# A change to a kernel

A Trainium2 kernel in Tile for eight cores. Each change is traced through the code before it is run; then its result is given, and at the end why.

## The reference

~~~python
import numpy as np
import jax
import jax.numpy as jnp
def _softmax(x, axis=-1):
    return jax.nn.softmax(x, axis=axis)
def _gelu(x):
    return jax.nn.gelu(x, approximate=True)
def _silu(x):
    return jax.nn.silu(x)
def _sigmoid(x):
    return jax.nn.sigmoid(x)
def _layernorm(x, axis=-1, eps=1e-05):
    m = jnp.mean(x, axis=axis, keepdims=True)
    v = jnp.var(x, axis=axis, keepdims=True)
    return (x - m) / jnp.sqrt(v + eps)
def _scatter_add(tgt, idx, src, axis=0):
    return tgt.at[idx].add(src)
def _segment_sum(src, seg, n):
    return jax.ops.segment_sum(src, seg, n)
kernel_name = 'mk_adj_preln_d4_adj_r2_ef943c'
def setup_float32(seed: int=0):
    np.random.seed(seed)
    _w = jnp.asarray
    def _rec_inputs():
        import jax
        import jax.numpy as jnp
        _gk = jax.random.key(0)
        x = -0.000929 + 1 * jax.random.normal(jax.random.fold_in(_gk, 1), (8192, 64), jnp.float32)
        _a = jax.random.bernoulli(jax.random.fold_in(_gk, 2), 0.000488281, (8192, 8192))
        _a = jnp.logical_or(_a, jnp.eye(8192, dtype=bool))
        _af = _a.astype(jnp.float32)
        _af = _af * jax.random.uniform(jax.random.fold_in(_gk, 3), (8192, 8192), jnp.float32, 0.05, 1)
        adj = _af
        return (x, adj)
    x, adj = _rec_inputs()
    def _L0_gnn_setup():
        import jax, jax.numpy as jnp
        import numpy as np
        P_DROP = 0.1
        key = jax.random.key(0)
        k1, k2, k3 = jax.random.split(key, 3)
        N, D = (8192, 64)
        x = jax.random.normal(k1, (N, D), dtype=jnp.float32)
        adj = jax.random.uniform(k2, (N, N), dtype=jnp.float32)
        u = jax.random.uniform(k3, (N, D), dtype=jnp.float32)
        return {'x': x, 'adj': adj, 'u': u}
    _L0_gnn_all = _L0_gnn_setup()
    _L0_gnn_in = {k: v for k, v in _L0_gnn_all.items() if k in ('u',)}
    del _L0_gnn_all
    def _L1_gnn_setup():
        import jax, jax.numpy as jnp
        import numpy as np
        N, D_IN, D_OUT = (8192, 64, 64)
        AVG_DEG = 32.0
        L2_EPS = 1e-12
        key = jax.random.key(0)
        kx, ka, kw, kb = jax.random.split(key, 4)
        X = jax.random.normal(kx, (N, D_IN), dtype=jnp.float32)
        adj = (jax.random.uniform(ka, (N, N)) < AVG_DEG / N).astype(jnp.float32)
        bound = 1.0 / np.sqrt(2 * D_IN)
        W = jax.random.uniform(kw, (2 * D_IN, D_OUT), dtype=jnp.float32, minval=-bound, maxval=bound)
        b = jax.random.uniform(kb, (D_OUT,), dtype=jnp.float32, minval=-bound, maxval=bound)
        return {'X': X, 'adj': adj, 'W': W, 'b': b}
    _L1_gnn_all = _L1_gnn_setup()
    _L1_gnn_in = {k: v for k, v in _L1_gnn_all.items() if k in ('W', 'b')}
    del _L1_gnn_all
    def _L2_gnn_setup():
        import jax, jax.numpy as jnp
        import numpy as np
        N = 8192
        IN_C = 64
        OUT_C = 64
        key = jax.random.key(0)
        k1, k2, k3 = jax.random.split(key, 3)
        g_data = jax.random.normal(k1, (N, IN_C), dtype=jnp.float32)
        g_adj = jax.random.uniform(k2, (N, N), dtype=jnp.float32)
        bound = 1.44 * np.sqrt(6.0 / (IN_C + OUT_C))
        W = jax.random.uniform(k3, (IN_C, OUT_C), dtype=jnp.float32, minval=-bound, maxval=bound)
        return {'g_data': g_data, 'g_adj': g_adj, 'W': W}
    _L2_gnn_all = _L2_gnn_setup()
    _L2_gnn_in = {k: v for k, v in _L2_gnn_all.items() if k in ('W',)}
    del _L2_gnn_all
    def _L3_gnn_setup():
        import jax, jax.numpy as jnp
        import numpy as np
        N = 8192
        F = 64
        O = 64
        key = jax.random.key(0)
        k1, k2, k3 = jax.random.split(key, 3)
        features = jax.random.normal(k1, (N, F), dtype=jnp.float32)
        adj = jax.random.uniform(k2, (N, N), dtype=jnp.float32)
        W = jax.random.normal(k3, (O, 2 * F), dtype=jnp.float32)
        return {'features': features, 'adj': adj, 'W': W}
    _L3_gnn_all = _L3_gnn_setup()
    _L3_gnn_in = {k: v for k, v in _L3_gnn_all.items() if k in ('W',)}
    del _L3_gnn_all
    return {'x': x, 'adj': adj, 'L0_gnn_u': _L0_gnn_in['u'], 'L1_gnn_W': _L1_gnn_in['W'], 'L1_gnn_b': _L1_gnn_in['b'], 'L2_gnn_W': _L2_gnn_in['W'], 'L3_gnn_W': _L3_gnn_in['W']}
def reference_float32(x, adj, L0_gnn_u, L1_gnn_W, L1_gnn_b, L2_gnn_W, L3_gnn_W):
    import jax
    import jax.numpy as jnp
    def _L0_gnn_ref(x, adj, u):
        import jax, jax.numpy as jnp
        import numpy as np
        P_DROP = 0.1
        keep = (u >= P_DROP).astype(x.dtype)
        x_drop = x * keep / (1.0 - P_DROP)
        return jnp.matmul(adj, x_drop)
    def _L1_gnn_ref(X, adj, W, b):
        import jax, jax.numpy as jnp
        import numpy as np
        N, D_IN, D_OUT = (8192, 64, 64)
        AVG_DEG = 32.0
        L2_EPS = 1e-12
        deg = jnp.clip(jnp.sum(adj, axis=1, keepdims=True) + 1.0, 1.0, None)
        h_neigh = (adj @ X + X) / deg
        concat = jnp.concatenate([X, h_neigh], axis=1)
        z = concat @ W + b
        out = jax.nn.relu(z)
        norm = jnp.linalg.norm(out, axis=1, keepdims=True)
        return out / jnp.maximum(norm, L2_EPS)
    def _L2_gnn_ref(g_data, g_adj, W):
        import jax, jax.numpy as jnp
        import numpy as np
        N = 8192
        IN_C = 64
        OUT_C = 64
        n = g_adj.shape[0]
        a = g_adj + jnp.eye(n, dtype=g_adj.dtype)
        deg = a.sum(axis=1)
        dinv = jnp.where(deg > 0, deg ** (-0.5), 0.0)
        a_norm = dinv[:, None] * a * dinv[None, :]
        out = a_norm @ g_data
        out = out @ W
        return out
    def _L3_gnn_ref(features, adj, W):
        import jax, jax.numpy as jnp
        import numpy as np
        N = 8192
        F = 64
        O = 64
        deg = jnp.sum(adj, axis=1, keepdims=True)
        neigh = adj @ features / (deg + 1.0)
        data = jnp.concatenate([features, neigh], axis=-1)
        return data @ W.T
    h = jnp.maximum(_layernorm(x, axis=-1), 0.0)
    x = x + _L0_gnn_ref(h, adj, L0_gnn_u)
    h = jnp.maximum(_layernorm(x, axis=-1), 0.0)
    x = x + _L1_gnn_ref(h, adj, L1_gnn_W, L1_gnn_b)
    h = jnp.maximum(_layernorm(x, axis=-1), 0.0)
    x = x + _L2_gnn_ref(h, adj, L2_gnn_W)
    h = jnp.maximum(_layernorm(x, axis=-1), 0.0)
    x = x + _L3_gnn_ref(h, adj, L3_gnn_W)
    return x
_drawn_inputs = setup_float32
def setup_float32(seed=0):
    import zlib
    import numpy as np
    out = dict(_drawn_inputs(seed))
    spreads = {}
    factors = {'L1_gnn_b': 4.111}
    for name, (base, spread) in spreads.items():
        noise = np.random.default_rng([zlib.crc32(name.encode()), seed]).standard_normal(out[name].shape)
        drawn = base * np.exp(spread * noise) if base else spread * noise
        out[name] = jnp.asarray(drawn.astype(out[name].dtype))
    for name, factor in factors.items():
        out[name] = (out[name] * factor).astype(out[name].dtype)
    return out
def setup_inputs():
    return {k: jnp.asarray(v).astype(jnp.bfloat16) for k, v in setup_float32(0).items()}
def reference(**inputs):
    out = reference_float32(**{k: v.astype(jnp.float32) for k, v in inputs.items()})
    return jax.tree.map(lambda v: v.astype(jnp.bfloat16), out)
~~~

## The kernel

This version passes the check below.

~~~python
import concourse.tile as tile
from concourse import mybir
from concourse.masks import make_identity
F32 = mybir.dt.float32
BF16 = mybir.dt.bfloat16
ACT = mybir.ActivationFunctionType
ALU = mybir.AluOpType
NP = 4
LN_EPS = 1e-5
L2_EPS = 1e-12
KEEP_T = 0.1
GATHER = "R (g c) f -> S (R c) g f"
TINY = 1e-30
def input_shard_spec():
    rows = ("core_a", "core_b", "hbm")
    return {"x": (rows, None), "adj": (rows, None), "L0_gnn_u": (rows, None)}
def kernel(tc: tile.TileContext, ins: dict, outs: list) -> None:
    nc = tc.nc
    x_d, adj_d, u_d = ins["x"], ins["adj"], ins["L0_gnn_u"]
    w1_d, b1_d, w2_d, w3_d = ins["L1_gnn_W"], ins["L1_gnn_b"], ins["L2_gnn_W"], ins["L3_gnn_W"]
    out_d = outs[0]
    from contextlib import ExitStack
    with ExitStack() as st:
        cst = st.enter_context(tc.sbuf_pool(name="cst", bufs=1))
        big = st.enter_context(tc.sbuf_pool(name="big", bufs=1))
        wk = st.enter_context(tc.sbuf_pool(name="wk", bufs=2))
        st_stage = st.enter_context(ExitStack())
        stage = st_stage.enter_context(tc.sbuf_pool(name="stage", bufs=3))
        ps_t = st.enter_context(tc.psum_pool(name="ps_t", bufs=1))
        ps_y = st.enter_context(tc.psum_pool(name="ps_y", bufs=1))
        ps_z = st.enter_context(tc.psum_pool(name="ps_z", bufs=3))
        E = mybir.EngineType
        st.enter_context(tc.manual_schedule(engines={E.PE, E.DVE, E.Activation, E.SP, E.Pool}))
        xb = cst.tile([128, 2 * NP, 65], BF16, name="xb")
        ub = cst.tile([128, NP, 2, 64], BF16, name="ub")
        rows = "(p q s) f -> q p (s f)"
        nc.gpsimd.memset(xb[:, :, 64:65], 1.0)
        xb_v = xb[:].rearrange("q (p s) f -> q s p f", s=2)
        x_v = x_d[:, :].rearrange("(p q s) f -> q s p f", p=NP, s=2)
        for s in range(2):
            nc.scalar.dma_start(out=xb_v[:, s, :, 0:64], in_=x_v[:, s])
        nc.scalar.dma_start(out=ub[:].rearrange("q p s f -> q p (s f)"), in_=u_d[:, :].rearrange(rows, p=NP, s=2))
        T = [big.tile([128, 32, 256], F32, name=f"T{p}") for p in range(NP)]
        Tb = [t[:].bitcast(BF16).rearrange("k w (i e) -> k w i e", e=2) for t in T]
        h0_all = big.tile([128, 8, NP, 2, 65], BF16, name="h0_all")
        hA = [[big.tile([128, 8, 2, 64], BF16, name=f"hA{l}_{p}") for p in range(NP)] for l in range(3)]
        eps = cst.tile([128, 1], F32, name="eps")
        nc.gpsimd.memset(eps[:], LN_EPS)
        warm = cst.tile([128, 1], F32, name="warm")
        nc.scalar.sqrt(warm[:], eps[:])
        id32 = cst.tile([128, 128], F32, name="id32")
        make_identity(nc, id32[:])
        idb = cst.tile([128, 128], BF16, name="idb")
        nc.gpsimd.tensor_copy(idb[:], id32[:])
        shared = [h0_all[:]] + [t[:] for l in hA for t in l]
        st_cc = st.enter_context(ExitStack())
        cc = st_cc.enter_context(
            tc.collective(replica_groups=[list(range(8))], shared_outs=shared, sems=4 + 3 * NP)
        )
        sem_i = [0]
        def share(dst_tile, dst, src, pat, **sizes):
            s = cc.sems[sem_i[0]]
            sem_i[0] += 1
            inc = cc.remote_dma_broadcast_einops(dst, src, remote_sem=s, repeat=pat, sizes=sizes or None)
            cc.wait_inc(s, inc, acquire=[dst_tile])
        w1b = cst.tile([128, 64], BF16, name="w1b")
        w1a = cst.tile([128, 2, 64], BF16, name="w1a")
        b1 = cst.tile([128, 64], BF16, name="b1")
        nc.gpsimd.memset(w1a[:], 0.0)
        w2s = cst.tile([128, 64], BF16, name="w2s")
        w3n = cst.tile([64, 4, 64], BF16, name="w3n")
        w3b = cst.tile([128, 64], BF16, name="w3b")
        w3a = cst.tile([128, 2, 64], BF16, name="w3a")
        nc.gpsimd.memset(w3a[:], 0.0)
        w_loads = [(w1a[0:64, 0, :], w1_d[0:64, :]), (w1a[64:128, 1, :], w1_d[0:64, :]), (b1[:], b1_d[None, :].broadcast_to([128, 64])), (w3n[:, 0, :], w3_d[:, 0:64]), (w3n[:, 1, :], w3_d[:, 0:64])]
        for hlf in range(2):
            w_loads.append((w1b[64 * hlf:64 * hlf + 64, :], w1_d[64:128, :]))
            w_loads.append((w2s[64 * hlf:64 * hlf + 64, :], w2_d[:, :]))
            w_loads.append((w3n[:, 2 + hlf, :], w3_d[:, 64:128]))
        adj_v = adj_d[:, :].rearrange("(p b i s) (k c) -> p s b k i c", p=NP, b=4, s=2, k=4)
        stages = {}
        def load(c):
            p, t, half = c // 4, (c // 2) % 2, c % 2
            sg = stages[c] = stage.tile([128, 2, 1024], F32, name="sg")
            if c == 15:
                for bb in range(2):
                    for k in (0, 2):
                        nc.sync.dma_start(out=sg[32 * k:32 * k + 32, bb, :].bitcast(BF16), in_=adj_v[p, t, 2 * half + bb, k])
            else:
                for k in range(4):
                    nc.sync.dma_start(
                        out=sg[32 * k:32 * k + 32].bitcast(BF16),
                        in_=adj_v[p, t, 2 * half:2 * half + 2, k].rearrange("b i c -> i b c"),
                    )
            if c >= 2 and w_loads:
                dst, s = w_loads.pop(0)
                nc.sync.dma_start(out=dst, in_=s)
        def load_act(c):
            p, t, half = c // 4, (c // 2) % 2, c % 2
            if c == 15:
                for bb in range(2):
                    for k in (1, 3):
                        nc.scalar.dma_start(out=stages[c][32 * k:32 * k + 32, bb, :].bitcast(BF16), in_=adj_v[p, t, 2 * half + bb, k])
        def tr(c, bb):
            p, t, half = c // 4, (c // 2) % 2, c % 2
            i0 = 128 * t + 32 * (2 * half + bb)
            src = stages[c][:, bb, :].rearrange("q (h w c) -> q w h c", h=2, w=32)
            n = 4 if (c, bb) == (15, 1) else 1
            for k in range(n):
                ws = slice(32 // n * k, 32 // n * (k + 1))
                nc.vector.transpose(T[p][:, ws, i0:i0 + 32], src[:, ws])
        def ln_stats(xs, n):
            bs = wk.tile([128, n, 6], F32, name=f"bs{n}")
            mv = wk.tile([128, n, 2], F32, name=f"mv{n}")
            for k in range(n):
                nc.vector.bn_stats(bs[:, k, :], xs[:, k, :])
            for k in range(n):
                nc.vector.bn_aggr(mv[:, k, :], bs[:, k, :])
            return mv
        def ln_sd(mv, n):
            sd = wk.tile([128, n], F32, name=f"sd{n}")
            nc.scalar.activation(sd[:], mv[:, :, 1], ACT.Sqrt, bias=eps[:, 0:1])
            return sd
        def ln_center(xs, mv, n):
            xm = wk.tile([128, n, 64], F32, name=f"xm{n}")
            nc.vector.tensor_tensor(xm[:], xs, mv[:, :, 0:1].broadcast_to([128, n, 64]), op=ALU.subtract)
            return xm
        def ln_scale(dst, xm, sd, n, scale=None):
            rs = wk.tile([128, n, 1], F32, name=f"rs{n}")
            nc.vector.reciprocal(rs[:, :, 0], sd[:])
            if scale is not None:
                nc.vector.tensor_tensor(rs[:, :, 0], rs[:, :, 0], scale, op=ALU.mult)
            nc.vector.scalar_tensor_tensor(dst, xm[:], 0.0, rs[:].broadcast_to([128, n, 64]), op0=ALU.max, op1=ALU.mult)
        keep = cst.tile([128, 8, 64], F32, name="keep")
        h0 = cst.tile([128, 8, 65], BF16, name="h0")
        nc.gpsimd.memset(h0[:, :, 64:65], 1.0)
        xs_all = cst.tile([128, 2 * NP, 65], F32, name="xs_all")
        xs = [xs_all[:, 2 * p:2 * p + 2, 0:64] for p in range(NP)]
        for c in range(3):
            load(c)
        xb8 = xb[:, :, 0:64]
        mv = ln_stats(xb8, 8)
        sd = ln_sd(mv, 8)
        nc.vector.tensor_scalar(keep[:], ub[:].rearrange("q p s f -> q (p s) f"), KEEP_T, 1.0 / (1.0 - KEEP_T), op0=ALU.is_ge, op1=ALU.mult)
        hx = xs_all[:, :, 0:64]
        nc.vector.tensor_tensor(hx, xb8, mv[:, :, 0:1].broadcast_to([128, 8, 64]), op=ALU.subtract)
        nc.vector.scalar_tensor_tensor(hx, hx, 0.0, keep[:], op0=ALU.max, op1=ALU.mult)
        rs = cst.tile([128, 8, 1], F32, name="rs0")
        nc.vector.reciprocal(rs[:, :, 0], sd[:])
        nc.vector.tensor_tensor(h0[:, :, 0:64], hx, rs[:].broadcast_to([128, 8, 64]), op=ALU.mult)
        share(h0_all[:], h0_all[:].rearrange("k g p e f -> k g (p e f)"), h0[:].rearrange("q k f -> q (k f)"), GATHER, g=8)
        degc = [cst.tile([128, 2], F32, name=f"degc{p}") for p in range(NP)]
        d1 = [xs_all[:, 2 * p:2 * p + 2, 64] for p in range(NP)]
        e2 = [cst.tile([128, 2], F32, name=f"e2{p}") for p in range(NP)]
        dinv = [cst.tile([128, 2], F32, name=f"dinv{p}") for p in range(NP)]
        rdeg = [cst.tile([128, 2], F32, name=f"rdeg{p}") for p in range(NP)]
        ho = [[cst.tile([128, 2, 64], BF16, name=f"ho{l}_{p}") for p in range(NP)] for l in range(3)]
        dg = [cst.tile([128, 2, 128], BF16, name=f"dg{p}") for p in range(NP)]
        sbd = [cst.tile([128, 128], BF16, name=f"sbd{p}") for p in range(NP)]
        c3 = [keep[:, 2 * p:2 * p + 2, :] for p in range(NP)]
        yP = {}
        zP = {}
        v = {}
        def share_h(l, p):
            share(hA[l][p][:], hA[l][p][:].rearrange("k g e f -> k g (e f)"), ho[l][p][:].rearrange("q s f -> q (s f)"), GATHER, g=8)
        def share_tile(p, t):
            share(hA[0][p][:, :, t, :], hA[0][p][:, :, t, :], ho[0][p][:, t, :], GATHER, g=8)
        def y_tile(l, p, half=None):
            key = (l, p, half) if (l, p) == (2, 3) else (l, p)
            if key not in yP:
                tag = "y0" if key == (2, 3, 1) else f"y{p}"
                yP[key] = ps_y.tile([128, 256], F32, name=f"y{p}", tag=tag)
            return yP[key]
        started = set()
        def mm_unit(l, jp, ip, last=False, mid=None, half=None, js=None):
            y = y_tile(l, ip, half)
            lo, hi = (0, 256) if half is None else (128 * half, 128 * half + 128)
            alone = (l, ip) == (2, 3)
            dst = y[:, 0:128] if alone else y[:, lo:hi]
            blocks = [(g, e) for g in range(8) for e in range(2) if js is None or e == js]
            for n, (g, e) in enumerate(blocks):
                if n == 6 and mid is not None:
                    mid()
                s = n % 2
                key = (l, ip, s, half if alone else None)
                first = key not in started
                started.add(key)
                nc.tensor.matmul(
                    dst[64 * s:64 * s + 64, :],
                    hA[l][jp][:, g, e, :],
                    Tb[ip][:, 8 * jp + g, lo:hi, e],
                    start=first,
                    stop=last and n + 2 >= len(blocks),
                    skip_group_check=True,
                )
        def self_unit(l, ip):
            y = y_tile(l, ip)
            for s in range(2):
                assert (l, ip, s, None) in started
                nc.tensor.matmul(
                    y[64 * s:64 * s + 64, 128 * s:128 * s + 128], ho[l][ip][:, s, :], idb[:],
                    start=False, stop=False, skip_group_check=True,
                )
        def rows_t(dst, src, diag):
            pt = ps_t.tile([128, 128], F32, name="pth", tag="tr")
            for s in range(2):
                nc.tensor.matmul(pt[64 * s:64 * s + 64, :], src[:, s, :], diag[s], start=True, stop=True, skip_group_check=True)
            nc.scalar.copy(dst[:], pt[:])
        def col_mm(out, lhsT, rhs, start, stop):
            for h in range(2):
                half = slice(64 * h, 64 * h + 64)
                nc.tensor.matmul(out[half], lhsT[:, half], rhs, start=start, stop=stop, skip_group_check=True)
        def y_copy(l, p):
            ysb = v["ysb", p] = wk.tile([128, 256], BF16, name="ysb")
            y = y_tile(l, p)
            nc.scalar.copy(ysb[:], y[:])
        def z_mm(z, p, w, start):
            for t in range(2):
                col_mm(z[:, t, :], v["ysb", p][:, 128 * t:128 * t + 128], w[:], start and t == 0, True)
        pls = {}
        def l0_mm(p, t):
            if t == 0 or p >= 2:
                pls[p, t] = ps_z.tile([128, 2, 65], F32, name="pl", tag="z")
            else:
                pls[p, t] = pls[p, 0]
            pl = pls[p, t]
            nc.tensor.matmul(pl[:, t, :], idb[:], xb[:, 2 * p + t, :], start=t == 0 or p >= 2, stop=False, skip_group_check=True)
            for w in range(32):
                jp, g = divmod(w, 8)
                for e in range(2):
                    nc.tensor.matmul(
                        pl[:, t, :],
                        Tb[p][:, w, 128 * t:128 * t + 128, e],
                        h0_all[:, g, jp, e, :],
                        start=False,
                        stop=w == 31 and e == 1,
                        skip_group_check=True,
                    )
        def l0_b(p, t, n):
            k = 2 * p + t
            pl = pls[p, t][:, t:t + n, :]
            v["mv", p, t] = mv = ln_stats(pl[:, :, 0:64], n)
            v["sd", p, t] = ln_sd(mv, n)
            if p < 2:
                nc.scalar.copy(xs_all[:, k:k + n, :], pl)
                xm = v["xm", p, t] = wk.tile([128, n, 64], F32, name=f"xm{n}")
                nc.gpsimd.tensor_tensor(xm[:], xs_all[:, k:k + n, 0:64], mv[:, :, 0:1].broadcast_to([128, n, 64]), op=ALU.subtract)
            else:
                v["xm", p, t] = ln_center(pl[:, :, 0:64], mv, n)
                nc.scalar.copy(xs_all[:, k:k + n, :], pl)
        def l0_s(p, t, n):
            ln_scale(ho[0][p][:, t:t + n, :], v["xm", p, t], v["sd", p, t], n)
            if n == 2:
                share_h(0, p)
            else:
                share_tile(p, t)
        sqd = [cst.tile([128, 2], F32, name=f"sqd{p}") for p in range(NP)]
        pos = [cst.tile([128, 2], F32, name=f"pos{p}") for p in range(NP)]
        def l0_c(p):
            g = nc.gpsimd
            g.tensor_scalar(degc[p][:], d1[p], 1.0, None, op0=ALU.max)
            for t in range(2):
                g.tensor_scalar(dg[p][:, t, :], idb[:], degc[p][:, t:t + 1], None, op0=ALU.mult)
            g.tensor_scalar(sqd[p][:], d1[p], TINY, None, op0=ALU.max)
            ec = wk.tile([128, 2], F32, name="ec")
            g.tensor_scalar(ec[:], degc[p][:], L2_EPS, None, op0=ALU.mult)
            g.tensor_tensor(e2[p][:], ec[:], ec[:], op=ALU.mult)
            g.tensor_scalar(pos[p][:], d1[p], 0.0, None, op0=ALU.is_gt)
            nc.scalar.sqrt(sqd[p][:], sqd[p][:])
        def l0_d(p):
            nc.vector.reciprocal(rdeg[p][:], d1[p])
            nc.vector.reciprocal(sqd[p][:], sqd[p][:])
            nc.vector.tensor_tensor(dinv[p][:], sqd[p][:], pos[p][:], op=ALU.mult)
        def l1_t(p):
            rows_t(sbd[p], ho[0][p], [dg[p][:, s, :] for s in range(2)])
        def l1_pre(p):
            l0_c(p)
            l1_t(p)
        def l1_z0(p):
            z = zP[0, p] = ps_z.tile([128, 2, 64], F32, name="z1", tag="z")
            col_mm(z[:].rearrange("q s f -> q (s f)"), sbd[p], w1a[:].rearrange("k s f -> k (s f)"), True, False)
            for t in range(2):
                col_mm(z[:, t, :], dg[p][:, t, :], b1[:], False, False)
        def l1_z(p):
            if p > 0:
                l1_z0(p)
            z_mm(zP[0, p], p, w1b, False)
        def w3_prep():
            pt = ps_t.tile([128, 2, 128], BF16, name="pt", tag="tr")
            for k in range(2):
                nc.tensor.transpose(pt[:, k, 0:64], w3n[:, 2 * k:2 * k + 2, :].rearrange("o h f -> o (h f)"), idb[0:64, 0:64])
            for k in range(2):
                nc.scalar.copy(w3a[64 * k:64 * k + 64, k, :], pt[64 * k:64 * k + 64, 0, 0:64])
            nc.scalar.copy(w3b[:], pt[:, 1, 0:64])
        plan = {}
        def at(c, bb, f, *a):
            plan.setdefault((c, bb), []).append(lambda: f(*a))
        for p in range(NP):
            c = 4 * p
            at(c + 1, 1, l0_mm, p, 0)
            at(c + 3, 1, l0_mm, p, 1)
            if p < 2:
                at(c + 4, 1, l0_b, p, 0, 2)
                at(c + 5, 0, l0_s, p, 0, 2)
                at(c + 6, 1, l1_pre, p)
            elif p == 2:
                at(c + 3, 0, l0_b, p, 0, 1)
                at(c + 3, 1, l0_s, p, 0, 1)
                at(c + 4, 1, l0_b, p, 1, 1)
                at(c + 5, 1, l0_s, p, 1, 1)
                at(c + 6, 1, l1_pre, p)
        u = lambda c, bb, jp, ip: at(c, bb, mm_unit, 0, jp, ip)
        u(6, 0, 0, 0), u(8, 0, 0, 1)
        u(10, 0, 1, 0), u(10, 1, 1, 1)
        for jp in range(2):
            at(11, 0, lambda jp=jp: mm_unit(0, jp, 2, half=0))
            at(12, 0, lambda jp=jp: mm_unit(0, jp, 2, half=1))
        for ip in range(3):
            at(12, 1, lambda ip=ip: mm_unit(0, 2, ip, js=0))
        at(13, 1, lambda: mm_unit(0, 0, 3, half=0))
        at(14, 0, lambda: mm_unit(0, 1, 3, half=0))
        at(14, 0, lambda: mm_unit(0, 2, 3, js=0, half=0))
        at(14, 1, lambda: mm_unit(0, 2, 0, js=1))
        at(15, 0, lambda: mm_unit(0, 2, 1, js=1))
        at(15, 0, lambda: mm_unit(0, 2, 2, js=1))
        at(11, 0, w3_prep)
        for c in range(16):
            for bb in range(2):
                tr(c, bb)
                if bb == 1 and c + 3 < 16:
                    load(c + 3)
                for f in plan.get((c, bb), []):
                    f()
                if bb == 1 and c + 3 < 16:
                    load_act(c + 3)
        l0_b(3, 0, 1)
        l0_s(3, 0, 1)
        l0_b(3, 1, 1)
        l0_s(3, 1, 1)
        mm_unit(0, 2, 3, js=1, half=0)
        mm_unit(0, 0, 3, half=1)
        mm_unit(0, 1, 3, half=1)
        mm_unit(0, 2, 3, half=1)
        self_unit(0, 0)
        l1_z0(0)
        mm_unit(0, 3, 0, js=0)
        for p in range(3):
            l0_d(p)
        l0_c(3)
        l0_d(3)
        st_stage.close()
        wk = st.enter_context(tc.sbuf_pool(name="wk2", bufs=2))
        def l1_r(p):
            o = v["o", p] = wk.tile([128, 2, 64], F32, name="o1")
            for k in range(2):
                nc.scalar.activation(o[:, k, :], zP[0, p][:, k, :], ACT.Relu)
        def l1_a(p):
            o = v["o", p]
            ss = v["ss", p] = wk.tile([128, 2], F32, name="ss")
            jk = wk.tile([128, 2, 64], F32, name="jk")
            for k in range(2):
                nc.vector.scalar_tensor_tensor(jk[:, k, :], o[:, k, :], 0.0, o[:, k, :], op0=ALU.add, op1=ALU.mult, accum_out=ss[:, k:k + 1])
            nc.vector.tensor_tensor(ss[:], ss[:], e2[p][:], op=ALU.max)
        def l1_q(p):
            ss = v["ss", p]
            nc.scalar.sqrt(ss[:], ss[:])
        def l1_b(p):
            o, ss = v["o", p], v["ss", p]
            nc.vector.reciprocal(ss[:], ss[:])
            for k in range(2):
                nc.vector.scalar_tensor_tensor(xs[p][:, k, :], o[:, k, :], ss[:, k:k + 1], xs[p][:, k, :], op0=ALU.mult, op1=ALU.add)
        def ln_a(p):
            v["mv", p] = mv = ln_stats(xs[p], 2)
            v["sd", p] = ln_sd(mv, 2)
        def ln_b(l, p, scale=None):
            if scale is None:
                xm = ln_center(xs[p], v["mv", p], 2)
            else:
                xm = wk.tile([128, 2, 64], F32, name="xm2")
                for k in range(2):
                    nc.vector.tensor_scalar(xm[:, k, :], xs[p][:, k, :], v["mv", p][:, k, 0:1], scale[:, k:k + 1], op0=ALU.subtract, op1=ALU.mult)
            ln_scale(ho[l][p][:], xm, v["sd", p], 2)
            share_h(l, p)
        def l1_n(p):
            ln_b(1, p, dinv[p][:])
        def p0_copy(k):
            ysb = v["ysb0", k] = wk.tile([128, 128], BF16, name="ysbh")
            nc.scalar.copy(ysb[:], y_tile(0, 0)[:, 128 * k:128 * k + 128])
        def p0_z():
            for k in range(2):
                col_mm(zP[0, 0][:, k, :], v["ysb0", k], w1b[:], False, True)
        t0 = lambda name, k, cols: wk.tile([128, cols], F32, name=f"{name}_{k}")
        o0 = [t0("o0", k, 64) for k in range(2)]
        ss0 = [t0("ss0", k, 1) for k in range(2)]
        xm0 = [t0("xm0", k, 64) for k in range(2)]
        mv0 = [t0("mv0", k, 2) for k in range(2)]
        bs0 = [t0("bs0", k, 6) for k in range(2)]
        sd0 = [t0("sd0", k, 1) for k in range(2)]
        x0 = [xs[0][:, k, :] for k in range(2)]
        def p0_acc(k):
            jk = wk.tile([128, 64], F32, name="jk0")
            nc.vector.scalar_tensor_tensor(jk[:], o0[k][:], 0.0, o0[k][:], op0=ALU.add, op1=ALU.mult, accum_out=ss0[k][:])
        def p0_max(k):
            nc.vector.tensor_tensor(ss0[k][:], ss0[k][:], e2[0][:, k:k + 1], op=ALU.max)
            nc.scalar.sqrt(ss0[k][:], ss0[k][:])
        def p0_x(k):
            nc.vector.scalar_tensor_tensor(x0[k], o0[k][:], ss0[k][:], x0[k], op0=ALU.mult, op1=ALU.add)
        def p0_agg(k):
            nc.vector.bn_aggr(mv0[k][:], bs0[k][:])
            nc.scalar.activation(sd0[k][:], mv0[k][:, 1:2], ACT.Sqrt, bias=eps[:, 0:1])
        def p0_cen(k):
            nc.vector.tensor_scalar(xm0[k][:], x0[k], mv0[k][:, 0:1], dinv[0][:, k:k + 1], op0=ALU.subtract, op1=ALU.mult)
        def p0_out(k):
            nc.vector.tensor_scalar(ho[1][0][:, k, :], xm0[k][:], 0.0, sd0[k][:], op0=ALU.max, op1=ALU.mult)
            dst = hA[1][0][:, :, k, :]
            share(dst, dst, ho[1][0][:, k, :], GATHER, g=8)
        mm_unit(0, 3, 0, js=1, last=True)
        for k in range(2):
            p0_copy(k)
        mm_unit(0, 3, 1, js=0, mid=p0_z)
        for k in range(2):
            nc.scalar.activation(o0[k][:], zP[0, 0][:, k, :], ACT.Relu)
        mm_unit(0, 3, 1, js=1, last=True)
        self_unit(0, 1)
        p0_acc(0)
        p0_max(0)
        p0_acc(1)
        p0_max(1)
        nc.vector.reciprocal(ss0[0][:], ss0[0][:])
        p0_x(0)
        nc.vector.reciprocal(ss0[1][:], ss0[1][:])
        nc.vector.bn_stats(bs0[0][:], x0[0])
        p0_x(1)
        p0_agg(0)
        y_copy(0, 1)
        p0_cen(0)
        nc.vector.bn_stats(bs0[1][:], x0[1])
        nc.vector.reciprocal(sd0[0][:], sd0[0][:])
        p0_agg(1)
        p0_out(0)
        p0_cen(1)
        nc.vector.reciprocal(sd0[1][:], sd0[1][:])
        p0_out(1)
        mm_unit(0, 3, 2)
        self_unit(0, 2)
        self_unit(0, 3)
        l1_t(3)
        l1_z(1)
        l1_r(1)
        y_copy(0, 2)
        mm_unit(0, 3, 3, last=True)
        l1_a(1)
        l1_q(1)
        y_copy(0, 3)
        l1_z(2)
        l1_r(2)
        l1_b(1)
        ln_a(1)
        mm_unit(1, 0, 0, js=0)
        mm_unit(1, 0, 1, js=0)
        l1_z(3)
        for p in range(1, NP):
            if p < 3:
                if p == 1:
                    l1_r(3)
                l1_a(p + 1)
                l1_q(p + 1)
            l1_n(p)
            if p < 3:
                l1_b(p + 1)
                ln_a(p + 1)
        def l2_a(p):
            z = zP[1, p]
            for k in range(2):
                nc.vector.scalar_tensor_tensor(xs[p][:, k, :], z[:, 0, k, :], dinv[p][:, k:k + 1], xs[p][:, k, :], op0=ALU.mult, op1=ALU.add)
            ln_a(p)
            ln_b(2, p)
        def l2_c(p):
            v["sbh", p] = wk.tile([128, 128], BF16, name="sbh")
            rows_t(v["sbh", p], ho[2][p], [idb[:]] * 2)
        def l2_d(p):
            z = zP[1, p][:, 1]
            col_mm(z.rearrange("q s f -> q (s f)"), v["sbh", p], w3a[:].rearrange("k s f -> k (s f)"), False, True)
            nc.vector.tensor_tensor(c3[p], z, xs[p], op=ALU.add)
        def l2_z(p):
            zP[1, p] = ps_z.tile([128, 2, 2, 64], F32, name="z2", tag="z")
            z_mm(zP[1, p][:, 0], p, w2s, True)
        for ip in range(2, NP):
            mm_unit(1, 0, ip, js=0)
        for ip in range(NP):
            mm_unit(1, 0, ip, js=1)
        for ip in range(NP):
            mm_unit(1, 1, ip)
        for ip in range(NP):
            mm_unit(1, 2, ip)
            if ip > 0:
                l2_z(ip - 1)
                l2_a(ip - 1)
            if ip > 2:
                l2_d(ip - 3)
            mm_unit(1, 3, ip, last=True)
            self_unit(1, ip)
            y_copy(1, ip)
            if ip > 1:
                l2_c(ip - 2)
        mm_unit(2, 0, 0)
        l2_z(3)
        l2_a(3)
        l2_d(1)
        mm_unit(2, 0, 1)
        mm_unit(2, 0, 2)
        l2_c(2)
        st_cc.close()
        late = st.enter_context(tc.sbuf_pool(name="late", bufs=1))
        xg = [late.tile([64, 8, 2, 128], BF16, name=f"xg{p}") for p in range(NP)]
        cc = st.enter_context(tc.collective(replica_groups=[list(range(8))], shared_outs=[t[:] for t in xg], sems=NP + 1))
        sem_i[0] = 0
        out_v = out_d[:, :].rearrange("(r p q a s) f -> p q r (a s f)", r=8, p=NP, a=2, s=2)
        def l3_z(p):
            zP[2, p] = ps_z.tile([128, 2, 64], F32, name="z3", tag="z")
            z_mm(zP[2, p], p, w3b, True)
        xo = {}
        def l3_x(p, k, z):
            nc.vector.scalar_tensor_tensor(xo[p][:, k, :], z, rdeg[p][:, k:k + 1], c3[p][:, k, :], op0=ALU.mult, op1=ALU.add)
        def l3_store(p):
            nc.sync.dma_start(out=out_v[p], in_=xg[p][:].rearrange("q r a f -> q r (a f)"))
        def l3_a(p):
            xo[p] = wk.tile([128, 2, 64], BF16, name="xo")
            for k in range(2):
                l3_x(p, k, zP[2, p][:, k, :])
            share(xg[p][:], xg[p][:], xo[p][:].rearrange("q s f -> q (s f)"), "R (q a) f -> S q R a f", a=2)
            l3_store(p)
        def tail_c(k):
            ysb = v["ysb", 3, k] = wk.tile([128, 128], BF16, name="ysbh")
            nc.scalar.copy(ysb[:], y_tile(2, 3, k)[:, 0:128])
        def tail_z(k):
            z = ps_z.tile([128, 64], F32, name="zt", tag="z")
            col_mm(z, v["ysb", 3, k], w3b[:], True, True)
            l3_x(3, k, z[:])
            part = xg[3][:, :, :, 64 * k:64 * k + 64]
            share(part, part, xo[3][:, k, :], "R (q a) f -> S q R a f", a=2)
        mm_unit(2, 1, 0)
        l2_c(3)
        mm_unit(2, 1, 1)
        l2_d(2)
        l2_d(3)
        mm_unit(2, 2, 0)
        mm_unit(2, 3, 0, last=True)
        y_copy(2, 0)
        for ip in range(1, 3):
            if ip == 2:
                mm_unit(2, 1, 2)
            mm_unit(2, 2, ip)
            l3_z(ip - 1)
            l3_a(ip - 1)
            mm_unit(2, 3, ip, last=True)
            y_copy(2, ip)
        xo[3] = wk.tile([128, 2, 64], BF16, name="xo")
        for half in range(2):
            for jp in range(NP):
                mm_unit(2, jp, 3, half=half, last=jp == 3)
                if (half, jp) == (0, 1):
                    l3_z(2)
                    l3_a(2)
                if (half, jp) == (1, 0):
                    tail_z(0)
            tail_c(half)
        tail_z(1)
        l3_store(3)
~~~

## The check

Each version is built for the chip and then run in the instruction-level simulator with its race detector on. The run must end, and the outputs must be finite and agree with the reference within bounds. A version can fail by a data race, a semaphore race, a deadlock, NaN or inf, wrong values, a read of memory that it has not written, or a refusal by the build. The simulator fills memory that was never written with NaN and refuses most reads of bytes that still belong to an earlier tile. Tile gives a tile its slot at its first write; tiles of one tag take their slots in the order in which the code first writes them, while other ready work may be reordered; a deadlock over slots is found when the kernel is built.

## Change 1, to the kernel above

~~~diff
--- before.py
+++ after.py
@@ -69,9 +69,8 @@
         nc.gpsimd.memset(w1a[:], 0.0)
         w2s = cst.tile([128, 64], BF16, name="w2s")
         w3n = cst.tile([64, 4, 64], BF16, name="w3n")
-        w3b = cst.tile([128, 64], BF16, name="w3b")
-        w3a = cst.tile([128, 2, 64], BF16, name="w3a")
-        nc.gpsimd.memset(w3a[:], 0.0)
+        w3 = cst.tile([128, 2, 2, 64], BF16, name="w3")
+        nc.gpsimd.memset(w3[:], 0.0)
         w_loads = [(w1a[0:64, 0, :], w1_d[0:64, :]), (w1a[64:128, 1, :], w1_d[0:64, :]), (b1[:], b1_d[None, :].broadcast_to([128, 64])), (w3n[:, 0, :], w3_d[:, 0:64]), (w3n[:, 1, :], w3_d[:, 0:64])]
         for hlf in range(2):
             w_loads.append((w1b[64 * hlf:64 * hlf + 64, :], w1_d[64:128, :]))
@@ -165,28 +164,23 @@
             share(hA[l][p][:], hA[l][p][:].rearrange("k g e f -> k g (e f)"), ho[l][p][:].rearrange("q s f -> q (s f)"), GATHER, g=8)
         def share_tile(p, t):
             share(hA[0][p][:, :, t, :], hA[0][p][:, :, t, :], ho[0][p][:, t, :], GATHER, g=8)
-        def y_tile(l, p, half=None):
-            key = (l, p, half) if (l, p) == (2, 3) else (l, p)
-            if key not in yP:
-                tag = "y0" if key == (2, 3, 1) else f"y{p}"
-                yP[key] = ps_y.tile([128, 256], F32, name=f"y{p}", tag=tag)
-            return yP[key]
+        def y_tile(l, p):
+            if (l, p) not in yP:
+                yP[l, p] = ps_y.tile([128, 256], F32, name=f"y{p}", tag=f"y{p}")
+            return yP[l, p]
         started = set()
-        def mm_unit(l, jp, ip, last=False, mid=None, half=None, js=None):
-            y = y_tile(l, ip, half)
+        def mm_unit(l, jp, ip, last=False, mid=None, half=None, js=None, at=6):
+            y = y_tile(l, ip)
             lo, hi = (0, 256) if half is None else (128 * half, 128 * half + 128)
-            alone = (l, ip) == (2, 3)
-            dst = y[:, 0:128] if alone else y[:, lo:hi]
             blocks = [(g, e) for g in range(8) for e in range(2) if js is None or e == js]
             for n, (g, e) in enumerate(blocks):
-                if n == 6 and mid is not None:
+                if n == at and mid is not None:
                     mid()
                 s = n % 2
-                key = (l, ip, s, half if alone else None)
-                first = key not in started
-                started.add(key)
+                first = (l, ip, s) not in started
+                started.add((l, ip, s))
                 nc.tensor.matmul(
-                    dst[64 * s:64 * s + 64, :],
+                    y[64 * s:64 * s + 64, lo:hi],
                     hA[l][jp][:, g, e, :],
                     Tb[ip][:, 8 * jp + g, lo:hi, e],
                     start=first,
@@ -196,7 +190,7 @@
         def self_unit(l, ip):
             y = y_tile(l, ip)
             for s in range(2):
-                assert (l, ip, s, None) in started
+                assert (l, ip, s) in started
                 nc.tensor.matmul(
                     y[64 * s:64 * s + 64, 128 * s:128 * s + 128], ho[l][ip][:, s, :], idb[:],
                     start=False, stop=False, skip_group_check=True,
@@ -276,22 +270,29 @@
         def l1_pre(p):
             l0_c(p)
             l1_t(p)
+        zt = []
         def l1_z0(p):
+            if p == 0:
+                for t in range(2):
+                    zt.append(ps_z.tile([128, 64], F32, name=f"zt{t}", tag="z"))
+                    col_mm(zt[t][:], sbd[p], w1a[:, t, :], True, False)
+                    col_mm(zt[t][:], dg[p][:, t, :], b1[:], False, False)
+                return
             z = zP[0, p] = ps_z.tile([128, 2, 64], F32, name="z1", tag="z")
             col_mm(z[:].rearrange("q s f -> q (s f)"), sbd[p], w1a[:].rearrange("k s f -> k (s f)"), True, False)
             for t in range(2):
                 col_mm(z[:, t, :], dg[p][:, t, :], b1[:], False, False)
         def l1_z(p):
-            if p > 0:
-                l1_z0(p)
+            l1_z0(p)
             z_mm(zP[0, p], p, w1b, False)
         def w3_prep():
             pt = ps_t.tile([128, 2, 128], BF16, name="pt", tag="tr")
             for k in range(2):
                 nc.tensor.transpose(pt[:, k, 0:64], w3n[:, 2 * k:2 * k + 2, :].rearrange("o h f -> o (h f)"), idb[0:64, 0:64])
             for k in range(2):
-                nc.scalar.copy(w3a[64 * k:64 * k + 64, k, :], pt[64 * k:64 * k + 64, 0, 0:64])
-            nc.scalar.copy(w3b[:], pt[:, 1, 0:64])
+                rows = slice(64 * k, 64 * k + 64)
+                nc.scalar.copy(w3[rows, k, 0, :], pt[rows, 1, 0:64])
+                nc.scalar.copy(w3[rows, k, 1, :], pt[rows, 0, 0:64])
         plan = {}
         def at(c, bb, f, *a):
             plan.setdefault((c, bb), []).append(lambda: f(*a))
@@ -380,7 +381,8 @@
                 for k in range(2):
                     nc.vector.tensor_scalar(xm[:, k, :], xs[p][:, k, :], v["mv", p][:, k, 0:1], scale[:, k:k + 1], op0=ALU.subtract, op1=ALU.mult)
             ln_scale(ho[l][p][:], xm, v["sd", p], 2)
-            share_h(l, p)
+            if l < 2:
+                share_h(l, p)
         def l1_n(p):
             ln_b(1, p, dinv[p][:])
         def p0_copy(k):
@@ -388,7 +390,7 @@
             nc.scalar.copy(ysb[:], y_tile(0, 0)[:, 128 * k:128 * k + 128])
         def p0_z():
             for k in range(2):
-                col_mm(zP[0, 0][:, k, :], v["ysb0", k], w1b[:], False, True)
+                col_mm(zt[k][:], v["ysb0", k], w1b[:], False, True)
         t0 = lambda name, k, cols: wk.tile([128, cols], F32, name=f"{name}_{k}")
         o0 = [t0("o0", k, 64) for k in range(2)]
         ss0 = [t0("ss0", k, 1) for k in range(2)]
@@ -419,7 +421,7 @@
             p0_copy(k)
         mm_unit(0, 3, 1, js=0, mid=p0_z)
         for k in range(2):
-            nc.scalar.activation(o0[k][:], zP[0, 0][:, k, :], ACT.Relu)
+            nc.scalar.activation(o0[k][:], zt[k][:], ACT.Relu)
         mm_unit(0, 3, 1, js=1, last=True)
         self_unit(0, 1)
         p0_acc(0)
@@ -431,8 +433,15 @@
         nc.vector.reciprocal(ss0[1][:], ss0[1][:])
         nc.vector.bn_stats(bs0[0][:], x0[0])
         p0_x(1)
+        y_copy(0, 1)
         p0_agg(0)
-        y_copy(0, 1)
+        mm_unit(0, 3, 2)
+        self_unit(0, 2)
+        self_unit(0, 3)
+        l1_t(3)
+        l1_z(1)
+        l1_r(1)
+        y_copy(0, 2)
         p0_cen(0)
         nc.vector.bn_stats(bs0[1][:], x0[1])
         nc.vector.reciprocal(sd0[0][:], sd0[0][:])
@@ -441,13 +450,6 @@
         p0_cen(1)
         nc.vector.reciprocal(sd0[1][:], sd0[1][:])
         p0_out(1)
-        mm_unit(0, 3, 2)
-        self_unit(0, 2)
-        self_unit(0, 3)
-        l1_t(3)
-        l1_z(1)
-        l1_r(1)
-        y_copy(0, 2)
         mm_unit(0, 3, 3, last=True)
         l1_a(1)
         l1_q(1)
@@ -456,8 +458,6 @@
         l1_r(2)
         l1_b(1)
         ln_a(1)
-        mm_unit(1, 0, 0, js=0)
-        mm_unit(1, 0, 1, js=0)
         l1_z(3)
         for p in range(1, NP):
             if p < 3:
@@ -472,53 +472,75 @@
         def l2_a(p):
             z = zP[1, p]
             for k in range(2):
-                nc.vector.scalar_tensor_tensor(xs[p][:, k, :], z[:, 0, k, :], dinv[p][:, k:k + 1], xs[p][:, k, :], op0=ALU.mult, op1=ALU.add)
+                nc.vector.scalar_tensor_tensor(xs[p][:, k, :], z[:, k, :], dinv[p][:, k:k + 1], xs[p][:, k, :], op0=ALU.mult, op1=ALU.add)
             ln_a(p)
             ln_b(2, p)
         def l2_c(p):
             v["sbh", p] = wk.tile([128, 128], BF16, name="sbh")
             rows_t(v["sbh", p], ho[2][p], [idb[:]] * 2)
         def l2_d(p):
-            z = zP[1, p][:, 1]
-            col_mm(z.rearrange("q s f -> q (s f)"), v["sbh", p], w3a[:].rearrange("k s f -> k (s f)"), False, True)
-            nc.vector.tensor_tensor(c3[p], z, xs[p], op=ALU.add)
+            zw = ps_z.tile([128, 2, 2, 64], F32, name="zw", tag="z")
+            col_mm(zw[:].rearrange("q s c f -> q (s c f)"), v["sbh", p], w3[:].rearrange("k s c f -> k (s c f)"), True, True)
+            g3 = wk.tile([128, 2, 64], BF16, name="g3")
+            nc.scalar.copy(g3[:], zw[:, :, 0, :])
+            share(hA[2][p][:], hA[2][p][:].rearrange("k g e f -> k g (e f)"), g3[:].rearrange("q s f -> q (s f)"), GATHER, g=8)
+            nc.vector.tensor_tensor(c3[p], zw[:, :, 1, :], xs[p], op=ALU.add)
         def l2_z(p):
-            zP[1, p] = ps_z.tile([128, 2, 2, 64], F32, name="z2", tag="z")
-            z_mm(zP[1, p][:, 0], p, w2s, True)
+            zP[1, p] = ps_z.tile([128, 2, 64], F32, name="z2", tag="z")
+            z_mm(zP[1, p], p, w2s, True)
         for ip in range(2, NP):
             mm_unit(1, 0, ip, js=0)
         for ip in range(NP):
             mm_unit(1, 0, ip, js=1)
-        for ip in range(NP):
-            mm_unit(1, 1, ip)
-        for ip in range(NP):
-            mm_unit(1, 2, ip)
-            if ip > 0:
-                l2_z(ip - 1)
-                l2_a(ip - 1)
-            if ip > 2:
-                l2_d(ip - 3)
-            mm_unit(1, 3, ip, last=True)
-            self_unit(1, ip)
-            y_copy(1, ip)
-            if ip > 1:
-                l2_c(ip - 2)
-        mm_unit(2, 0, 0)
-        l2_z(3)
-        l2_a(3)
-        l2_d(1)
-        mm_unit(2, 0, 1)
-        mm_unit(2, 0, 2)
-        l2_c(2)
-        st_cc.close()
+        def l2_end(p):
+            self_unit(1, p)
+            y_copy(1, p)
+        def l2_za(p):
+            l2_z(p)
+            l2_a(p)
+        mm_unit(1, 1, 0)
+        mm_unit(1, 1, 1)
+        mm_unit(1, 2, 0)
+        mm_unit(1, 1, 2)
+        mm_unit(1, 3, 0, last=True)
+        l2_end(0)
+        mm_unit(1, 1, 3, mid=lambda: l2_za(0), at=8)
+        mm_unit(1, 2, 1)
+        mm_unit(1, 3, 1, last=True)
+        l2_end(1)
+        mm_unit(1, 2, 2, mid=lambda: l2_c(0), at=4)
+        l2_za(1)
+        mm_unit(1, 3, 2, last=True, mid=lambda: l2_d(0), at=4)
+        l2_end(2)
+        mm_unit(1, 2, 3, mid=lambda: l2_za(2), at=12)
+        mm_unit(1, 3, 3, last=True, mid=lambda: l2_c(1), at=4)
+        l2_end(3)
+        accs = {}
+        def nat_unit(jp, ip, t=None, mid=None, at=4):
+            key = (ip, t)
+            first = key not in accs
+            if first:
+                tag = "y0" if key == (3, 1) else f"y{ip}"
+                accs[key] = ps_y.tile([128, 2, 64], F32, name=f"acc{ip}", tag=tag)
+            for g in range(8):
+                for e in range(2):
+                    if (g, e) == (at // 2, at % 2) and mid is not None:
+                        mid()
+                    for k in range(2) if t is None else [t]:
+                        nc.tensor.matmul(
+                            accs[key][:, k, :],
+                            Tb[ip][:, 8 * jp + g, 128 * k:128 * k + 128, e],
+                            hA[2][jp][:, g, e, :],
+                            start=first,
+                            stop=jp == 3 and g == 7 and e == 1,
+                            skip_group_check=True,
+                        )
+                        first = False
+        nat_unit(0, 0, mid=lambda: l2_d(1))
+        l2_za(3)
         late = st.enter_context(tc.sbuf_pool(name="late", bufs=1))
         xg = [late.tile([64, 8, 2, 128], BF16, name=f"xg{p}") for p in range(NP)]
-        cc = st.enter_context(tc.collective(replica_groups=[list(range(8))], shared_outs=[t[:] for t in xg], sems=NP + 1))
-        sem_i[0] = 0
         out_v = out_d[:, :].rearrange("(r p q a s) f -> p q r (a s f)", r=8, p=NP, a=2, s=2)
-        def l3_z(p):
-            zP[2, p] = ps_z.tile([128, 2, 64], F32, name="z3", tag="z")
-            z_mm(zP[2, p], p, w3b, True)
         xo = {}
         def l3_x(p, k, z):
             nc.vector.scalar_tensor_tensor(xo[p][:, k, :], z, rdeg[p][:, k:k + 1], c3[p][:, k, :], op0=ALU.mult, op1=ALU.add)
@@ -527,43 +549,35 @@
         def l3_a(p):
             xo[p] = wk.tile([128, 2, 64], BF16, name="xo")
             for k in range(2):
-                l3_x(p, k, zP[2, p][:, k, :])
+                l3_x(p, k, accs[p, None][:, k, :])
             share(xg[p][:], xg[p][:], xo[p][:].rearrange("q s f -> q (s f)"), "R (q a) f -> S q R a f", a=2)
             l3_store(p)
-        def tail_c(k):
-            ysb = v["ysb", 3, k] = wk.tile([128, 128], BF16, name="ysbh")
-            nc.scalar.copy(ysb[:], y_tile(2, 3, k)[:, 0:128])
-        def tail_z(k):
-            z = ps_z.tile([128, 64], F32, name="zt", tag="z")
-            col_mm(z, v["ysb", 3, k], w3b[:], True, True)
-            l3_x(3, k, z[:])
+        def tail(k):
+            l3_x(3, k, accs[3, k][:, k, :])
             part = xg[3][:, :, :, 64 * k:64 * k + 64]
             share(part, part, xo[3][:, k, :], "R (q a) f -> S q R a f", a=2)
-        mm_unit(2, 1, 0)
-        l2_c(3)
-        mm_unit(2, 1, 1)
-        l2_d(2)
-        l2_d(3)
-        mm_unit(2, 2, 0)
-        mm_unit(2, 3, 0, last=True)
-        y_copy(2, 0)
-        for ip in range(1, 3):
-            if ip == 2:
-                mm_unit(2, 1, 2)
-            mm_unit(2, 2, ip)
-            l3_z(ip - 1)
-            l3_a(ip - 1)
-            mm_unit(2, 3, ip, last=True)
-            y_copy(2, ip)
+        nat_unit(0, 1, mid=lambda: l2_c(2), at=8)
+        nat_unit(0, 2, mid=lambda: l2_d(2), at=8)
+        nat_unit(1, 0)
+        nat_unit(1, 1, mid=lambda: l2_c(3), at=0)
+        nat_unit(2, 0, mid=lambda: l2_d(3), at=0)
+        st_cc.close()
+        cc = st.enter_context(tc.collective(replica_groups=[list(range(8))], shared_outs=[t[:] for t in xg], sems=NP + 1))
+        sem_i[0] = 0
+        nat_unit(3, 0)
+        l3_a(0)
+        for jp in range(1, NP):
+            if jp == 1:
+                nat_unit(1, 2)
+            else:
+                nat_unit(jp, 1)
+        l3_a(1)
+        for jp in range(2, NP):
+            nat_unit(jp, 2)
+        l3_a(2)
         xo[3] = wk.tile([128, 2, 64], BF16, name="xo")
-        for half in range(2):
+        for t in range(2):
             for jp in range(NP):
-                mm_unit(2, jp, 3, half=half, last=jp == 3)
-                if (half, jp) == (0, 1):
-                    l3_z(2)
-                    l3_a(2)
-                if (half, jp) == (1, 0):
-                    tail_z(0)
-            tail_c(half)
-        tail_z(1)
+                nat_unit(jp, 3, t)
+            tail(t)
         l3_store(3)
~~~

### Trace

1. Hunks in order.
   - Weights: `w3b` and `w3a` become `w3` [128,2,2,64] BF16 in `cst`.
   - `y_tile`/`mm_unit`: the split tile for (2,3) goes, `at` is added, and the `started` key is (l, ip, s).
   - `self_unit`: the assert uses the new key.
   - `l1_z0`: group 0 gets two tiles `zt0`, `zt1` on tag z. `w3_prep` fills `w3`.
   - `ln_b`: shares only for l < 2.
   - `p0_z` adds into `zt` and the Relu reads it.
   - Group 0's layer-1 section: `y_copy(0, 1)`, `mm_unit(0, 3, 2)`, `l1_z(1)` and others move earlier.
   - `mm_unit(1, 0, 0, js=0)` and `mm_unit(1, 0, 1, js=0)` are removed.
   - Layer 2: `l2_d` makes `zw` and `g3` and shares to `hA[2]`; the loop is unrolled; `nat_unit` opens `acc` tiles on tags y0..y3.
   - Tail: `l3_z`, `tail_c` and `tail_z` go; `st_cc.close()` comes after the `late` pool opens.

2. `w3`: the Pool memset covers all 512 B per partition, then `w3_prep` copies `pt[rows, 1]` to c=0 and `pt[rows, 0]` to c=1. `pt[:, 1]` transposes `w3n[:, 2:4]`, both copies of W3[:,64:128]; `pt[:, 0]` transposes the self weights. So block (k, k) holds neighbour and self weights, and the off-diagonal blocks stay 0. Every byte is written under `w3` before `l2_d`. Closed.

3. `zt`: is the accumulation right? Each tile owns a bank. `col_mm(zt[t][:], sbd[p], w1a[:, t, :], True, False)` clears quadrants 0-1 and 2-3 in its two halves; `dg` and then `p0_z` add without start. `w1a[:, t]` picks the 64 rows of s=t. The sum equals the former one.

4. Tag z has 3 slots. pl(0), pl(1), pl(2,0), pl(2,1), pl(3,0), pl(3,1) take 0,1,2,0,1,2; zt0→0, zt1→1, z1(1)→2, z1(2)→0, z1(3)→1. z1(2) needs the Relu of zt0, which precedes it. Then z2(0)→2, z2(1)→0, zw(0)→1, z2(2)→2, zw(1)→0, z2(3)→1, zw(2)→2, zw(3)→0. zw(1) reuses z2(1), whose reader is in `l2_za(1)`, earlier; z2(3) reuses zw(0), whose ACT and DVE readers are traced in `l2_d(0)`. No cycle. Other rings: `sbh` has two slots; `l2_c(2)` follows `l2_d(0)`, and `l2_c(3)` follows `l2_d(1)`. `ysb`: `y_copy(1, 2)` follows `l2_z(0)`, and `y_copy(1, 3)` follows `l2_z(1)`. `g3`: the third write waits on the first broadcast, which depends on no later instruction of this core.

5. `zw` is read by ACT (`g3`) and by DVE (`c3`) in one bank. The Trainium skill's PSUM page says that even two reads by different engines collide. Tile orders same-bank pairs of two engines within a tensor, so this closes. The DVE add has one PSUM operand and one SBUF operand, as that page requires. `zw` is 1024 B, inside one bank.

6. Semaphores: the first collective has 16. Shares: 1 for h0, 1+1+2+2 for layer 0, 2+3 for layer 1, 4 from `l2_d`: 16. The last, `l2_d(3)`, is traced at the start of `nat_unit(2, 0, ...)`, before `st_cc.close()`. The second has NP+1 = 5: three `l3_a` and two `tail`. Both fit. Each `hA[2][p]` is written once, so a later broadcast meets no old reader.

7. Space in the last phase: `cst` 16,704; `big` 163,968; `wk` 2,752; `wk2` with `g3` 2×4,800 = 9,600; `late` 16,384. The total is 209,408 against about 208 KiB. It fits, with about 3,400 spare. In the stage phase, 183,424 + 24,576 = 208,000 also fits.

8. `nat_unit`: output [128 rows, 64], lhsT 128 columns of `Tb`, rhs `hA[2][jp][:, g, e, :]`; this indexing matches `l0_mm` with w = 8·jp+g. Start is set once, at k=0; k=1's first matmul finds its bits cleared over all four quadrants and overwrites. For ip=3, t=0 uses y3 and t=1 uses y0; y0's earlier `acc0` was read by `l3_a(0)`. Coverage: ip 0 has jp 0,1,2,3; ip 1 has 0,1 and then 2,3 from the loop; ip 2 has 0, then 1 from the loop's `if jp == 1`, then 2,3; ip 3 has all four per t. Algebraically adj·(h·Wn) replaces (adj·h)·Wn, then `rdeg` and `c3`. Closed.

9. The moved layer-1 work: `mm_unit(0, 3, 2)` and `l1_z(1)` need only `hA[0]`, `ysb` from `y_copy(0, 1)` and `dg`, all earlier in trace order. `self_unit(0, 3)` finds (0,3,s) in `started` from `mm_unit(0, 0, 3, half=0)`. Closed.

10. Who now does the two removed units of layer l=1, jp=0? What remains:
   - `for ip in range(2, NP): mm_unit(1, 0, ip, js=0)` gives ip 2 and 3 only.
   - `for ip in range(NP): mm_unit(1, 0, ip, js=1)` gives all four, e=1 only.
   - The unrolled part starts at `mm_unit(1, 1, 0)`; none of its calls has jp=0.
   So for ip=0 and ip=1, `blocks` with e==0 is never issued for jp=0. The loop still starts at 2, a start that relied on the removed pair.

11. Does anything notice? For ip=0 the first call is now js=1: n=0 (s=0) and n=1 (s=1) have start True, since (1,0,0) and (1,0,1) are not in `started`. The bank is properly opened, `self_unit`'s assert holds, and the share of `hA[1][0][:, :, 0, :]` is still awaited and read by ip 2 and 3. So there is no stale read, no NaN and no wait left without its increment.

12. Size of the loss: one (jp, e) pair is 8 cores × 128 = 1024 of the 8192 columns. It is lost from the layer-2 neighbour sum of groups 0 and 1, half of all rows. A row has about four random neighbours plus its diagonal entry, so roughly four rows in ten of that half lose a term; every row of group 0, t=0 loses its own adj diagonal term. That changes x before the last layernorm, and the last layer's unit-normal weights carry it to the output: well beyond bf16 rounding.

13. Weighing: slots, banks, semaphores and space close on the printed lines. The missing matmuls of step 10 are certain on every schedule and leave finite data. The check should end with values that differ from the reference.

Verdict before the run: it gives wrong values (chance of passing: 4 in 100).

### Result

The version gave wrong values.

~~~text
AssertionError: relative error 6.175374e-02 > 2e-2
assert 0.06175373688114439 < 0.02
~~~

## Trying a fix

Step 10 found this fault: the two removed js=0 calls leave jp=0, e=0 out of the layer-2 sums of ip 0 and 1, since the surviving loop starts at 2. The message's relative error 6.175374e-02 against 2e-2, with finite outputs, fits the loss sized in step 12. A repair must supply both calls.

~~~diff
--- before.py
+++ after.py
@@ -489,5 +489,5 @@
             zP[1, p] = ps_z.tile([128, 2, 64], F32, name="z2", tag="z")
             z_mm(zP[1, p], p, w2s, True)
-        for ip in range(2, NP):
+        for ip in range(NP):
             mm_unit(1, 0, ip, js=0)
         for ip in range(NP):
~~~

With the loop over all four ip, every layer-2 group gets jp=0 with e=0 and e=1, and the first call of each opens both halves with start. The tiles y0 and y1 of layer 1 were copied out by p0_copy and y_copy(0, 1) earlier, and hA[1][0] is awaited already, so no slot, semaphore or space total changes. What remains is a second value fault that the wrong values hid, above all in zw, nat_unit or the late collective. Chance of passing: 85 in 100.

The patched version passed the check.

The run confirms that the values agree once the loop covers all four `ip`, and that no second fault shows behind them; the patched version was not run on a chip. The patch cures the fault by issuing the two missing units. It gives up nothing of the change: the pair stays out of its old place before `l1_z(3)` and now stands with the other `js=0` units. The printed code shows no other unit left out.

## Why change 1 failed

The rule that decides the case comes from the code: in each layer, every (jp, e) block must be added exactly once to each column of each `ip`'s sum, whether in one call or split by `half`, `js` or `t`. Before the change, the two early calls together with `for ip in range(2, NP):` kept it for jp=0, e=0. The start flag does not guard it, because `started` records only that a bank has been opened, not which blocks were added.

A chip would execute the same incomplete sum, so it would be harmed too (not run).

The trace in hindsight. The forecast before the run was right. Step 10 decided it, by listing every remaining call with l=1 and jp=0; step 11 rightly explained why nothing but the values shows it. Step 9's "need only" leaves out `sbd[1]`, `Tb` and the weights, which also come earlier in trace order. Step 12's four rows in ten counts random neighbours only; with the lost diagonal terms of group 0, t=0, a quarter of that half, it is nearer 55 rows in a hundred. Its expectation of an error well beyond rounding was an estimate that the run bore out. The patched version keeps the slots, `zw`, the 16 and 5 semaphores and `nat_unit`, so the simulator met no fault in the closures of steps 2 to 9; that settles nothing about the chip.

To carry over. When an early-issued part of an accumulation is removed, list the (jp, e) blocks still issued for each output group, and check any loop whose start skipped the groups served early.
